# A change to a kernel

A Trainium2 kernel in raw Bass. Each change is traced through the code before it is run; then its result is given, and at the end why.

## The inputs

From the reference program:

~~~python
kernel_name = 'mk_gnn_ffn_d2_gnn_r8_8cd1f0'
~~~

The reference program's inputs, by name, type and shape:

~~~text
x: float32 [6250, 256]
src: int32 [206250]
dst: int32 [206250]
L0_gnn_W: float32 [256, 256]
L0_gnn_a_left: float32 [8, 32]
L0_gnn_a_right: float32 [8, 32]
L0_ffn_W_gat: float32 [256, 16]
L0_ffn_att_src: float32 [4, 4]
L0_ffn_att_dst: float32 [4, 4]
L0_ffn_b_gat: float32 [16]
L0_ffn_ln_gamma: float32 [16]
L0_ffn_ln_beta: float32 [16]
L0_ffn_W1: float32 [4, 256, 512]
L0_ffn_b1: float32 [4, 512]
L0_ffn_W2: float32 [4, 512, 256]
L0_ffn_b2: float32 [4, 256]
L0_ffn_edge_index: int32 [2, 131072]
L1_gnn_weight: float32 [4, 256, 64]
L1_gnn_att_src: float32 [1, 4, 64]
L1_gnn_att_dst: float32 [1, 4, 64]
L1_gnn_bias: float32 [256]
L1_ffn_router_w: float32 [8, 256]
L1_ffn_w1: float32 [8, 682, 256]
L1_ffn_w2: float32 [8, 256, 682]
L1_ffn_w3: float32 [8, 682, 256]
~~~

## The kernel

This version passes the check below. Parts that the changes do not touch are left out, as marked.

~~~python
from contextlib import ExitStack
import concourse.bass as bass
from concourse import mybir
ALU = mybir.AluOpType
ACT = mybir.ActivationFunctionType
AX = mybir.AxisListType
F32 = mybir.dt.float32
I32 = mybir.dt.int32
ds = bass.ds
P = 128
N = 6250
D = 256
NT = 49
NR = NT * P
NTP = 50
NP = NTP * P
# ... lines 17 to 27 left out
WB = 4
# ... lines 29 to 35 left out
    def __init__(self, name, E, F, RS):
        self.name, self.E, self.F, self.RS = name, E, F, RS
        self.RING, self.RU = RS // SLOTS, RS // UNIT
        self.total = P * F
        self.rows = self.total // ROW + 2
        self.max_slots = E + E // P + NT * (CH + 2 * UNIT) + 3 * RS
class Scope:
    def __init__(self, nc, tag, keep=None):
        self.nc, self.tag, self.st, self.sems = nc, tag, ExitStack(), []
        self.keep = keep or self.st
    def __enter__(self):
        return self
    def __exit__(self, *a):
        if self.sems and a[0] is None:
            for x in self.sems:
                self.nc.gpsimd.sem_clear(x)
            self.nc.all_engine_barrier()
        return self.st.__exit__(*a)
    def sb(self, name, shape, dt=F32):
        return self.st.enter_context(self.nc.sbuf_tensor(f"{self.tag}_{name}", shape, dt))
    def ps(self, name, shape, dt=F32):
        return self.st.enter_context(self.nc.psum_tensor(f"{self.tag}_{name}", shape, dt))
    def sem(self, name):
        self.sems.append(self.st.enter_context(self.nc.semaphore(f"{self.tag}_{name}")))
        return self.sems[-1]
    def pool_sem(self, name):
        return self.keep.enter_context(self.nc.semaphore(f"{self.tag}_{name}"))
class Count:
    def __init__(self, sem, base=0):
        self.sem, self.base, self.n = sem, base, 0
    def inc(self, ins, by=1):
        ins.then_inc(self.sem, by)
        self.n += by
        return ins
    def wait(self, eng):
        eng.wait_ge(self.sem, self.base + self.n)
    def link(self, eng, ins):
        self.inc(ins)
        self.wait(eng)
# ... lines 75 to 92 left out
        self.bufs, self.turned, self.sign, self.ident = bufs, turned, sign, ident
        self.cmp_done, self.in_psum, self.copied = cmp_done, turned_in_psum, copied
        self.at = []
# ... lines 96 to 177 left out
class ListSort:
    def __init__(self, cfg, key, payload, clamp, words, firsts, copies):
        self.cfg, self.key, self.payload, self.clamp = cfg, key, payload, clamp
        self.words, self.firsts, self.copies = words, firsts, copies
    def allocate(self, s, S, turned=None):
# ... lines 183 to 187 left out
        self.ids_ready, self.stored, self.ids_stored = s.sem("ids_ready"), s.sem("stored"), s.sem("ids_stored")
# ... lines 189 to 191 left out
    def load(self, eng):
        F, E = self.cfg.F, self.cfg.E
        full, rest = E // F, E % F
# ... lines 195 to 200 left out
    def store(self, nc, eng):
        F = self.cfg.F
# ... lines 203 to 236 left out
            def _(sp):
                ls.load(sp)
                ls.store(nc, sp)
                ls.wait_words(sp)
            @block.vector
            def _(dve):
                ls.clear(dve)
                ls.pack(dve)
                ls.so.vector(dve)
                ls.separate(dve)
            @block.tensor
            def _(pe):
                ls.so.tensor(pe)
            @block.scalar
            def _(act):
                ls.so.scalar(act)
# ... lines 253 to 255 left out
def rank_nodes(nc, ls, starts, inv, info, ell, S, after=None, done=0, storing=False, beside=None, zero=None):
# ... lines 257 to 259 left out
    U, NG = 7, NT // 7
# ... lines 261 to 264 left out
    with Scope(nc, f"rank{cfg.name}", S["keep"]) as s:
# ... lines 266 to 295 left out
        ridx, win, slots = s.sb("ridx", [P, 1], I32), s.sb("win", [P, ROW], I32), s.sb("slots", [P, WIN], I32)
        wshift, wpick = s.sb("wshift", [P, WIN + 8]), [s.sb(f"wpick{i}", [P, WIN + 8]) for i in range(2)]
        empty = s.sb("empty", [P, 2 * cfg.RS], I32)
        made, loaded, searched, qready = s.sem("made"), s.sem("loaded"), s.sem("searched"), s.sem("qready")
        got_row = [s.pool_sem(f"got_row{i}") for i in range(2)]
        counted, startd, st_stored, near_made = s.sem("counted"), s.sem("startd"), s.sem("st_stored"), s.sem("near_made")
# ... lines 302 to 306 left out
        info_done, info_stored, sp_passed, act_passed, self_stored = s.sem("info_done"), s.sem("info_stored"), s.sem("sp_passed"), s.sem("act_passed"), s.sem("self_stored")
        win_step, win_ready, win_full, win_stored, pool_passed, empty_done, stage_stored = [s.sem(n) for n in
            ("win_step", "win_ready", "win_full", "win_stored", "pool_passed", "empty_done", "stage_stored")]
# ... lines 310 to 325 left out
        with nc.Block() as block:
            @block.sync
            def _(sp):
# ... lines 329 to 353 left out
                with sp.Fori(0, left) as i:
# ... lines 355 to 362 left out
                    with sp.Fori(0, n) as w:
                        sp.wait_ge(win_full, w0 + w + 1)
                        sp.sem_inc(sp_passed, 1)
                        sp.dma_start(ell[:, ds(nc.s_assert_within(c0 + (w * WIN + 1), 0, cfg.max_slots - WIN, skip_runtime_bounds_check_because="a window's slots lie within the list's"), WIN)],
                                     slots[:, :]).then_inc(win_stored, 16)
                        sp.wait_ge(win_stored, (w0 + w + 1) * 16)
                        sp.sem_inc(sp_passed, 1)
                last = sp.value_load(inf[0:1, I_C0 + NT:I_C0 + NT + 1], min_val=1, max_val=cfg.max_slots - 2 * cfg.RS)
                sp.wait_ge(made, 5)
                sp.dma_start(ell[:, ds(last, 2 * cfg.RS)], empty[:, :]).then_inc(empty_done, 16)
                sp.wait_ge(empty_done, 16)
                if beside:
                    beside.last_sync(sp)
# ... lines 376 to 381 stand in the diff
                          allow_small_or_imprecise_dtypes=True).then_inc(made, 1)
                pool.memset(empty[:, :], DUMMY).then_inc(made, 1)
                pool.memset(stage[:, :], DUMMY).then_inc(made, 1)
                rows = words.rearrange("(r c) -> r c", c=COARSE)
                if beside:
                    beside.gpsimd(pool, 0)
                pool.wait_ge(qready, 1)
                for i in range(2 * NSEARCH):
                    if i >= 2:
                        pool.wait_ge(counted, (i - 1) * HALF)
                    for v in range(HALF):
                        t = i * HALF + v
                        pool.indirect_dma_start(out=row[i % 2][:, v * COARSE:(v + 1) * COARSE], out_offset=None, in_=rows,
                                                in_offset=bass.IndirectOffsetOnAxis(ap=qi[:, t:t + 1], axis=0)).then_inc(got_row[i % 2], 16)
                if beside:
                    beside.gpsimd(pool, 1)
                def starts_of(g):
                    for t in range(g * U, g * U + U):
                        pool.indirect_dma_start(out=start_g[:, t:t + 1], out_offset=None, in_=starts.rearrange("(n a) -> n a", a=1),
                                                in_offset=bass.IndirectOffsetOnAxis(ap=node_i[:, R0 + t:R0 + t + 1], axis=0)).then_inc(got_start[g % 2], 16)
                def windows_of(g):
# ... lines 403 to 405 left out
                    for u in range(U):
                        pool.indirect_dma_start(out=wide[g % 2][:, u * ROW:(u + 1) * ROW], out_offset=None, in_=copies.rearrange("c (r w) -> (c r) w", w=ROW),
                                                in_offset=bass.IndirectOffsetOnAxis(ap=widx[:, g * U + u:g * U + u + 1], axis=0)).then_inc(got_wide[g % 2], 16)
                def ranks_of(g):
                    for t in range(g * U, g * U + U):
                        pool.indirect_dma_start(out=inv.rearrange("(n a) -> n a", a=1), in_=rank_i[:, t:t + 1], in_offset=None,
                                                out_offset=bass.IndirectOffsetOnAxis(ap=node_i[:, R0 + t:R0 + t + 1], axis=0)).then_inc(inv_set, 16)
# ... lines 413 to 440 left out
            def _(dve):
# ... lines 442 to 554 left out
                def take(g):
# ... lines 556 to 560 left out
                    for k, (by, n) in enumerate(((4, 66), (2, 64), (1, 63))):
# ... lines 562 to 564 left out
                        ins = dve.tensor_tensor(dst[:, :, 0:n], src[:, :, 0:n], shift[:, :, 0:n], ALU.add)
# ... lines 566 to 679 left out
    S = {"ident": outer.sb("ident", [P, P]), "sign": outer.sb("sign", [P, 8]), "keep": outer.st}
# ... lines 681 to 683 left out
        made, step = s.sem("made"), s.sem("step")
        with nc.Block() as block:
            @block.gpsimd
            def _(pool):
                pool.memset(S["ident"][:, :], 0.0).then_inc(made, 1)
                pool.iota(pi[:, :], [[0, 1]], base=0, channel_multiplier=1).then_inc(made, 1)
                pool.wait_ge(made, 2)
                pool.affine_select(out=S["ident"][:, :], in_=S["ident"][:, :], compare_op=ALU.not_equal, fill=1.0, base=0,
                                   pattern=[[-1, P]], channel_multiplier=1).then_inc(made, 1)
            @block.vector
            def _(dve):
                dve.wait_ge(made, 3)
                st = Count(step)
                st.link(dve, dve.tensor_scalar(sh[:, :], pi[:, :], 1, None, ALU.logical_shift_left))
                st.link(dve, dve.tensor_tensor(sh[:, :], sh[:, :], pi[:, :], ALU.bitwise_xor))
                for r in range(8):
                    st.inc(dve.tensor_scalar(g[:, r:r + 1], sh[:, :], r, 1, ALU.logical_shift_right, ALU.bitwise_and))
                st.wait(dve)
                st.link(dve, dve.tensor_copy(gf[:, :], g[:, :]))
                st.link(dve, dve.tensor_scalar(S["sign"][:, :], gf[:, :], -2.0, 1.0, ALU.mult, ALU.add))
    return S
class Stream:
    def __init__(self, nc, s, cfg, RW, table, ell, info):
        self.nc, self.cfg, self.RW, self.table, self.ell, self.info = nc, cfg, RW, table, ell, info
        self.inf = s.sb("info", [1, INFO], I32)
        self.idx = [s.sb(f"idx{i}", [P, SLOTS], I32) for i in range(cfg.RING)]
        self.ring = s.sb("ring", [P, cfg.RS * RW])
        self.info_in, self.start_pool, self.ready, self.taken = s.sem("info_in"), s.sem("start_pool"), s.sem("ready"), s.sem("taken")
        self.idx_in = [s.sem(f"idx_in{i}") for i in range(cfg.RING)]
        self.got = [s.pool_sem(f"got{i}") for i in range(cfg.RING)]
        self.sp_passed, self.dve_passed, self.act_passed = s.sem("sp_passed"), s.sem("dve_passed"), s.sem("act_passed")
# ... lines 715 to 760 left out
    def __init__(self, parts=()):
        self.parts = parts
        self.cuts = []
        for ls, lo, hi, first, last in parts:
            n = last - first
            self.cuts.append([lo + (hi - lo) * i // n for i in range(n + 1)])
# ... lines 767 to 772 left out
        for ls, lo, hi, first, last in self.parts:
# ... lines 774 to 776 left out
        for ls, lo, hi, first, last in self.parts:
# ... lines 778 to 780 left out
        for (ls, lo, hi, first, last), cut in zip(self.parts, self.cuts):
# ... lines 782 to 788 left out
        for (ls, lo, hi, first, last), cut in zip(self.parts, self.cuts):
# ... lines 790 to 792 left out
        for (ls, lo, hi, first, last), cut in zip(self.parts, self.cuts):
# ... lines 794 to 798 left out
        for ls, lo, hi, first, last in self.parts:
# ... lines 800 to 817 left out
        st = Stream(nc, s, cfg, RW, table, ell, info)
        ring, taken = st.ring, st.taken
# ... lines 820 to 824 left out
        const, tstep, added, cstep, tail = s.sem("const"), s.sem("tstep"), s.sem("added"), s.sem("cstep"), s.sem("tail")
        scored, probs, blank, used = s.sem("scored"), s.sem("probs"), s.sem("blank"), s.sem("used")
# ... lines 827 to 831 left out
            def _(sp):
                st.sync(sp)
            @block.gpsimd
            def _(pool):
                st.gpsimd(pool)
# ... lines 837 to 978 left out
        st = Stream(nc, s, cfg, RW, table, ell, info)
        ring, taken = st.ring, st.taken
        er, m, bm, mn = s.sb("er", [P, H]), s.sb("m", [P, H]), s.sb("bm", [P, H]), s.sb("mn", [P, H])
        chunk, score, negs = s.sb("chunk", [P, (SJ + 2 * UNIT) * RW]), s.sb("score", [P, SC + H]), s.sb("negs", [P, (SJ + 2 * UNIT) * H])
        weighted, summed = s.sb("weighted", [P, SJ * CW]), s.sb("summed", [P, CW])
# ... lines 984 to 991 left out
            def _(sp):
                st.sync(sp)
            @block.gpsimd
            def _(pool):
                st.gpsimd(pool)
# ... lines 997 to 1080 left out
            def _(pe):
                pe.wait_ge(ffn.weights_in, ffn.nweights * 16)
                with pe.Fori(0, NTP // 2) as b:
                    ffn.tensor(pe, b)
# ... lines 1085 to 1120 left out
    EX, HID, TB = 4, 512, 2
    def __init__(self, xt, w1, b1, w2, b2, y, S):
        self.xt_d, self.w1_d, self.b1_d, self.w2_d, self.b2_d, self.y_d, self.S = xt, w1, b1, w2, b2, y, S
    def allocate(self, nc, s):
        EX, HID = self.EX, self.HID
        self.nc = nc
        self.xt = s.sb("xt", [P, 2 * 2 * P])
        self.w1 = s.sb("w1", [P, EX * 2 * HID])
        self.w2 = s.sb("w2", [P, EX * 4 * D])
        self.b1, self.b2 = s.sb("b1", [P, EX * 4]), s.sb("b2", [P, EX * D])
        self.ht = s.sb("ht", [P, EX * 4 * 2 * P])
        self.ysb = s.sb("ysb", [P, 2 * EX * D])
        self.hp, self.yp = s.ps("hp", [P, self.TB * 4 * P]), s.ps("yp", [P, 2 * EX * D])
        self.weights_in, self.xt_in, self.h_made, self.gelu = s.sem("weights_in"), s.sem("xt_in"), s.sem("h_made"), s.sem("gelu")
        self.y_made, self.y_copied, self.y_stored, self.xt_used = [s.sem(n) for n in ("y_made", "y_copied", "y_stored", "xt_used")]
# ... lines 1136 to 1167 left out
        W = self.EX * D
# ... lines 1169 to 1173 left out
        HID = self.HID
# ... lines 1175 to 1203 left out
U = 5
ROUNDS = NTP // U
HT = NTP // 2
def choose(dve, st, score, E, tri, work, prob):
    gt, eq, rank, keep, mx = work
# ... lines 1209 to 1220 left out
    def __init__(self, nc, k, H, C, x_in, x_out, table, weights, agg=None, inv=None, extra=None):
        self.nc, self.k, self.H, self.C, self.W = nc, k, H, C, H * C + 2 * H if k < 3 else EX
        self.x_in, self.x_out, self.table, self.weights, self.agg, self.inv, self.extra = x_in, x_out, table, weights, agg, inv, extra
        self.steps = ROUNDS + 2
    def allocate(self, s, S):
        k, W = self.k, self.W
        self.ident = S["ident"]
        self.x = [s.sb(f"x{i}", [P, U * D]) for i in range(self.XB)]
        self.xn, self.xt = [s.sb(f"xn{i}", [P, U * D]) for i in range(2)], [s.sb(f"xt{i}", [P, U * D]) for i in range(2)]
# ... lines 1230 to 1244 left out
        self.st = Count(self.step)
# ... lines 1246 to 1278 left out
        k, wc3, weights, w_in = self.k, self.wc3, self.weights, self.w_in
# ... lines 1280 to 1353 left out
        k, H, C, wc3, st = self.k, self.H, self.C, self.wc3, self.st
# ... lines 1355 to 1365 left out
        for kc in range(2 if k < 3 else 0):
# ... lines 1367 to 1371 left out
        st = self.st
# ... lines 1373 to 1376 left out
        keep = self.keep[:, :, :]
# ... lines 1378 to 1405 left out
        st, z, keep = self.st, self.z, self.keep[:, :, :]
# ... lines 1407 to 1414 left out
        st.inc(dve.tensor_copy(self.extra["rank"][:, a:b, :], self.rank[:, :, :]))
# ... lines 1416 to 1423 left out
        st.link(dve, dve.tensor_tensor(self.extra["gate"][:, a:b, :], prob, all_columns(z), ALU.mult))
# ... lines 1425 to 1429 left out
        k, st = self.k, self.st
# ... lines 1431 to 1472 left out
        k, W = self.k, self.W
# ... lines 1474 to 1513 left out
        k, W = self.k, self.W
# ... lines 1515 to 1548 left out
            def _(sp):
                dn.first_sync(sp)
                for j in range(dn.steps):
                    dn.sync(sp, j)
                dn.last_sync(sp)
            @block.gpsimd
            def _(pool):
                dn.gpsimd(pool, 0)
                dn.gpsimd(pool, 1)
            @block.vector
            def _(dve):
                dn.first_vector(dve)
                for j in range(dn.steps):
                    dn.vector(dve, j)
                    if j == HT // U + 2:
                        dn.gate(dve, 0)
                dn.gate(dve, 1)
            @block.tensor
            def _(pe):
                for j in range(dn.steps):
                    dn.tensor(pe, j)
            @block.scalar
            def _(act):
                for j in range(dn.steps):
                    dn.scalar(act, j)
                    if j == HT // U + 2:
                        dn.gate_scalar(act, 0)
                dn.gate_scalar(act, 1)
def prepare(nc, x, x0, tables, zeroed, S):
    with Scope(nc, "prep") as s:
# ... lines 1579 to 1581 left out
        cleared, filled, stored, step = s.sem("cleared"), s.sem("filled"), s.sem("stored"), s.sem("step")
        rest = N - (NT - 1) * P
        n = 0
        with nc.Block() as block:
            @block.vector
            def _(dve):
                dve.memset(z[:, :], 0.0).then_inc(cleared, 1)
                st = Count(step)
                for e, (t, H) in zip(empty, tables):
                    RW = t.shape[1]
                    st.link(dve, dve.memset(e[:, :], 0.0))
                    st.link(dve, dve.memset(e[:, RW - 2 * H:RW - H], NEG))
                dve.sem_inc(filled, 1)
            @block.sync
            def _(sp):
# ... lines 1597 to 1607 left out
                sp.wait_ge(filled, 1)
                for e, (t, H) in zip(empty, tables):
                    st.inc(sp.dma_start(t[DUMMY:DUMMY + 1, :], e[:, :]), 16)
                st.wait(sp)
EX = 8
HID = 682
HJ = 6
# ... lines 1615 to 1637 stand in the diff
        self.w1, self.w2, self.w3, self.w13t, self.w2t, self.ident = w1, w2, w3, w13t, w2t, ident
        self.parts = 3 * EX
        self.segs = [(0, 1)] + [(1 + i * 4, 4) for i in range((NT - 1) // 4)]
# ... lines 1641 to 1671 left out
    def turn(self, pe, p):
        e, q = p // 3, p % 3
        piece = [P] * (HJ - 1) + [HR]
# ... lines 1675 to 1677 left out
        if q < 2:
            for kc in range(2):
                for j, m in enumerate(piece):
                    at = kc * self.KC + j * P
                    mm = pe.transpose(self.ps[:, at:at + m], self.n13[q][0:m, j * D + kc * P:j * D + (kc + 1) * P], self.ident[0:m, 0:m])
        else:
            for j, m in enumerate(piece):
                for c in range(2):
                    mm = pe.transpose(self.ps[0:m, j * D + c * P:j * D + (c + 1) * P], self.n2[:, c * HID + j * P:c * HID + j * P + m], self.ident[:, :])
        mm.then_inc(self.turned, 1)
    def keep(self, act, p):
        e, q = p // 3, p % 3
        act.wait_ge(self.turned, p + 1)
        if q < 2:
# ... lines 1692 to 1695 left out
            if q == 1:
                act.wait_ge(self.kept, e * 4 + 2)
                act.dma_start(self.w13t[e], self.t13[:, :]).then_inc(self.t13_stored, 16)
        else:
# ... lines 1700 to 1704 left out
            act.dma_start(self.w2t[e, :, 0:5 * D], self.t2[:, 0:5 * D]).then_inc(self.t2_stored, 16)
            act.dma_start(self.w2t[e, 0:HR, 5 * D:6 * D], self.t2[0:HR, 5 * D:6 * D]).then_inc(self.t2_stored, 16)
        if e + 1 < EX:
            self.load(act, e + 1, q)
    def end_scalar(self, act):
# ... lines 1710 to 1716 stand in the diff
        real, fake, below, ones = s.sb("real", [P, NTP]), s.sb("fake", [P, NTP]), s.sb("below", [P, P]), s.sb("ones", [P, P])
        sel, run, per = s.sb("sel", [P, EX, NTP]), s.sb("run", [P, EX, NTP]), s.sb("per", [P, EX])
        sums = s.ps("sums", [P, 2 * EX])
        tiles_i, tiles, ends, base = s.sb("tiles_i", [P, EX], I32), s.sb("tiles", [P, EX]), s.sb("ends", [P, EX]), s.sb("base", [P, EX])
# ... lines 1721 to 1730 stand in the diff
            def _(act):
                w13, w2, w_in = R["w13"], R["w2"], R["w_in"]
                for e in range(EX):
                    act.dma_start(w13[:, e * W13:(e + 1) * W13], w13t[e, :, :]).then_inc(w_in, 16)
                    act.dma_start(w2[:, e * W2:e * W2 + 5 * D], w2t[e, :, 0:5 * D]).then_inc(w_in, 16)
                    act.dma_start(w2[0:HR, e * W2 + 5 * D:(e + 1) * W2], w2t[e, 0:HR, 5 * D:6 * D]).then_inc(w_in, 16)
                act.wait_ge(w_in, EX * 48)
            @block.gpsimd
            def _(pool):
                pool.iota(node[:, :], [[P, NTP]], base=0, channel_multiplier=1).then_inc(made, 1)
                for c in range(2):
# ... lines 1742 to 1763 stand in the diff
                pe.matmul(sums[:, 0:EX], below[:, :], per[:, :], start=True, stop=True)
                pe.matmul(sums[:, EX:2 * EX], ones[:, :], per[:, :], start=True, stop=True).then_inc(summed, 1)
            @block.vector
            def _(dve):
                st = Count(step)
                dve.wait_ge(made, 5)
# ... lines 1770 to 1775 stand in the diff
                st.inc(dve.tensor_copy(tau[:, :], tau_i[:, :]))
                st.link(dve, dve.tensor_scalar(prod[:, :, :], rk[:, :, :], 1.5, None, ALU.is_lt))
                st.link(dve, dve.tensor_tensor(sel[:, :, :].rearrange("p e t -> p t e"), prod[:, :, :], real[:, :].unsqueeze(2).to_broadcast([P, NTP, EX]), ALU.mult))
# ... lines 1779 to 1782 left out
                dve.sem_inc(counted, 1)
                dve.wait_ge(summed, 1)
# ... lines 1785 to 1788 left out
                st.link(dve, dve.tensor_tensor(base[:, :], ends[:, :], tiles[:, :], ALU.subtract))
                st.link(dve, dve.tensor_scalar(base[:, :], base[:, :], float(P), -1.0, ALU.mult, ALU.add))
# ... lines 1791 to 1847 stand in the diff
                    for kc in range(2):
                        for c in range(4):
# ... lines 1850 to 1949 stand in the diff
    lists = [
        (Cfg("0", 206250, 2048, 96), a["dst"], a["src"], None, 8, 32),
        (Cfg("1", 131072, 1024, 96), a["L0_ffn_edge_index"][1], a["L0_ffn_edge_index"][0], N - 1, 4, 4),
        (Cfg("2", 206250, 2048, 96), a["src"], a["dst"], None, 4, 64),
    ]
    x0, x1, x2, x3 = [dram(nc, f"x{i}", (NP, D)) for i in range(4)]
    xt1 = dram(nc, "xt1", (NTP, P, 2 * P))
    y1 = dram(nc, "y1", (NP, 4 * D))
    tabs, outs, invs, infos, ells, starts = [], [], [], [], [], []
    for i, (cfg, key, payload, clamp, H, C) in enumerate(lists):
        RW = H * C + 2 * H
# ... lines 1961 to 1966 left out
    with Scope(nc, "all") as outer:
        S = constants(nc, outer)
        prepare(nc, a["x"], x0, [(tabs[i], lists[i][4]) for i in range(3)], [o[NR:NP, :] for o in outs], S)
        sorts = [ListSort(cfg, key, payload, clamp, dram(nc, f"words{i}", (cfg.total,)), dram(nc, f"firsts{i}", (cfg.total // COARSE,)),
# ... lines 1971 to 1977 stand in the diff
        dense = [
            DenseBeside(nc, 0, 8, 32, x0, None, tabs[0],
# ... lines 1980 to 1983 left out
            DenseBeside(nc, 2, 4, 64, x1, x2, tabs[2],
                        {"w": a["L1_gnn_weight"], "neigh": a["L1_gnn_att_dst"].rearrange("a h c -> a (h c)"), "mine": a["L1_gnn_att_src"].rearrange("a h c -> a (h c)"),
                         "gamma": a["L0_ffn_ln_gamma"], "beta": a["L0_ffn_ln_beta"], "b_gat": a["L0_ffn_b_gat"]},
                        agg=outs[1], inv=invs[1], extra={"y": y1}),
        ]
# ... lines 1989 to 1995 stand in the diff
                sorts[1].allocate(soon, S)
                share = Beside([(sorts[1], 0, len(sorts[1].so.steps), 0, 17), (sorts[2], 0, EARLY, 17, len(SEGS))])
                aggregate(nc, lists[0][0], 8, 32, tabs[0], infos[0], ells[0], outs[0], True, S, share, SEGS)
            rank(1, after=sorts[2], done=EARLY, beside=dense[1])
        ffn = SmallExperts(xt1, a["L0_ffn_W1"], a["L0_ffn_b1"], a["L0_ffn_W2"], a["L0_ffn_b2"], y1, S)
        aggregate_small(nc, lists[1][0], 4, 4, tabs[1], infos[1], ells[1], outs[1], S, ffn)
        rank(2, beside=dense[2])
# ... lines 2003 to 2016 stand in the diff
def kernel(**inputs):
    import numpy as np
# ... lines 2019 to 2031 left out
~~~

## The check

Each version is built for the chip and then run in the instruction-level simulator with its race detector on. The run must end, and the outputs must be finite and agree with the reference within bounds. A version can fail by a data race, a semaphore race, a deadlock, NaN or inf, wrong values, a read of memory that it has not written, or a refusal by the build. The simulator fills memory that was never written with NaN and refuses most reads of bytes that still belong to an earlier tile. The race detector takes semaphore waits and drains, with what follows from them, as order. Queue order serves between TensorE's matmuls and transposes, except in the row-tile case below; on another engine it does not order a compute instruction's write after an earlier compute instruction's read, whatever the distance. It also counts as data races, when nothing orders them, two engines on one PSUM bank and 32-partition quadrant, reads included; two matmuls from different row tiles of one tiling mode into one bank and quadrant; and two Pool instructions in which different Q7 cores both read or both write the same 16 partitions, the cores being counted from each operand's start partition. A wait on an engine's compute instruction covers its earlier compute instructions. Most reads of SBUF or PSUM bytes last written under another tensor's name are refused, padding included.

## Change 1, to the kernel above

~~~diff
--- before.py
+++ after.py
@@ -376,6 +376,8 @@
             @block.gpsimd
             def _(pool):
                 pool.iota(thr_i, [[P, NTP]], base=0, channel_multiplier=1).then_inc(made, 1)
+                if zero:
+                    zero.gpsimd(pool)
                 pool.iota(vrow_i[:, :], [[1, P]], base=0, channel_multiplier=P).then_inc(made, 1)
                 pool.iota(rank_i[:, :], [[P, NTP]], base=0, channel_multiplier=1).then_inc(made, 1)
                 pool.iota(iota_w[:, :], [[1, SW - 1]], base=0, channel_multiplier=0,
@@ -1615,23 +1617,26 @@
 HR = HID - 5 * P
 MT = (2 * N + EX * (P - 1)) // P
 SPARE = MT * P
-SLOT_ROWS = SPARE + 4 * P
-class ExpertRowsZero:
-    def __init__(self, xe, ye):
-        self.xe, self.ye = xe, ye
+LT = MT + 4
+class EmptySlots:
+    def __init__(self, slots):
+        self.slots = slots
     def allocate(self, s):
-        self.z = s.sb("z", [P, 7 * D])
-        self.zeroed, self.zeros_stored = s.sem("zeroed"), s.sem("zeros_stored")
+        self.entry, self.dest = s.sb("entry", [P, LT, 4], I32), s.sb("dest", [P, LT], I32)
+        self.made, self.filled, self.slots_stored = s.sem("dest_made"), s.sem("filled"), s.sem("slots_stored")
+    def gpsimd(self, pool):
+        pool.iota(self.dest[:, :], [[0, LT]], base=2 * NP, channel_multiplier=1).then_inc(self.made, 1)
     def vector(self, dve):
-        dve.memset(self.z[:, :], 0.0).then_inc(self.zeroed, 1)
+        fl = Count(self.filled)
+        fl.link(dve, dve.memset(self.entry[:, :, :], NP - 1))
+        fl.inc(dve.memset(self.entry[:, :, 2], 0))
+        dve.wait_ge(self.made, 1)
+        fl.inc(dve.tensor_copy(self.entry[:, :, 1], self.dest[:, :]))
     def scalar(self, act):
-        act.wait_ge(self.zeroed, 1)
-        with act.Fori(0, MT // 7) as i:
-            act.dma_start(self.xe[ds(i * (7 * P), 7 * P), :].rearrange("(p a) d -> p (a d)", p=P), self.z[:, :]).then_inc(self.zeros_stored, 16)
-        for rows in (self.xe, self.ye):
-            act.dma_start(rows[SPARE:SLOT_ROWS, :].rearrange("(p a) d -> p (a d)", p=P), self.z[:, 0:4 * D]).then_inc(self.zeros_stored, 16)
+        act.wait_ge(self.filled, 3)
+        act.dma_start(self.slots.rearrange("(p t) w -> p (t w)", t=LT), self.entry[:, :, :].rearrange("p t w -> p (t w)")).then_inc(self.slots_stored, 16)
     def end_scalar(self, act):
-        act.wait_ge(self.zeros_stored, (MT // 7 + 2) * 16)
+        act.wait_ge(self.slots_stored, 16)
 class WeightTurns:
     KC = 6 * P
     def __init__(self, w1, w2, w3, w13t, w2t, ident):
@@ -1710,7 +1715,7 @@
         act.wait_ge(self.t13_stored, EX * 16)
         act.wait_ge(self.t2_stored, EX * 32)
 W13, W2 = 4 * HID, HJ * D
-def dispatch(nc, xn3, xe, w13t, w2t, R, S):
+def dispatch(nc, slots, w13t, w2t, R, S):
     with Scope(nc, "dispatch", S["keep"]) as s:
         node, spare, tau_i = s.sb("node", [P, NTP], I32), s.sb("spare", [P, 2, NTP], I32), s.sb("tau_i", [1, MT + 1], I32)
         pq = s.sb("pq", [P, P], I32)
@@ -1721,10 +1726,10 @@
         one8 = s.sb("one8", [P, EX])
         is_k, prod, posf = s.sb("is_k", [P, NTP, EX]), s.sb("prod", [P, NTP, EX]), s.sb("posf", [P, NTP])
         cmp, tef, tau = s.sb("cmp", [1, MT + 1, EX]), s.sb("tef", [1, MT + 1]), s.sb("tau", [1, MT + 1])
-        pos5 = s.sb("pos5", [P, 2, U], I32)
-        rows = s.sb("rows", [P, 2 * U * D])
-        made, step, counted, summed, ready, loaded, used, sp_passed, pool_passed, set5 = [s.sem(n) for n in
-            ("made", "step", "counted", "summed", "ready", "loaded", "used", "sp_passed", "pool_passed", "set5")]
+        pos_i, lane, where = s.sb("pos_i", [P, NTP], I32), s.sb("lane", [P, NTP], I32), s.sb("where", [P, 2, NTP], I32)
+        entry = s.sb("entry", [P, 2, NTP, 4], I32)
+        gates = entry[:, :, :, :].bitcast(F32)
+        made, step, counted, summed, placed = [s.sem(n) for n in ("made", "step", "counted", "summed", "placed")]
         scattered = s.pool_sem("scattered")
         with nc.Block() as block:
             @block.scalar
@@ -1742,22 +1747,12 @@
                     pool.iota(spare[:, c, :], [[2 * P, NTP]], base=SPARE - 2 * P * (NT - 1) + c * P, channel_multiplier=1).then_inc(made, 1)
                 pool.iota(tau_i[:, :], [[1, MT + 1]], base=0, channel_multiplier=0).then_inc(made, 1)
                 pool.iota(pq[:, :], [[1, P]], base=0, channel_multiplier=-1).then_inc(made, 1)
-                with pool.Fori(0, ROUNDS) as i:
-                    pool.wait_ge(set5, i * 2 + 2)
-                    pool.wait_ge(loaded, i * 16 + 16)
-                    pool.sem_inc(pool_passed, 1)
-                    for u in range(U):
-                        for c in range(2):
-                            pool.indirect_dma_start(out=xe, in_=rows[:, u * D:(u + 1) * D], in_offset=None,
-                                                    out_offset=bass.IndirectOffsetOnAxis(ap=pos5[:, c, u:u + 1], axis=0)).then_inc(scattered, 16)
-                pool.wait_ge(scattered, ROUNDS * 2 * U * 16)
-            @block.sync
-            def _(sp):
-                with sp.Fori(0, ROUNDS) as i:
-                    sp.wait_ge(scattered, i * (2 * U * 16))
-                    sp.sem_inc(sp_passed, 1)
-                    sp.dma_start(rows[:, 0:U * D].rearrange("p (u d) -> p u d", u=U), xn3[ds(i * (U * P), U * P), :].rearrange("(u p) d -> p u d", p=P)).then_inc(loaded, 16)
-                sp.wait_ge(loaded, ROUNDS * 16)
+                for c in range(2):
+                    pool.wait_ge(placed, c + 1)
+                    for t in range(NTP):
+                        pool.indirect_dma_start(out=slots, in_=entry[:, c, t, :], in_offset=None,
+                                                out_offset=bass.IndirectOffsetOnAxis(ap=where[:, c, t:t + 1], axis=0)).then_inc(scattered, 16)
+                pool.wait_ge(scattered, 2 * NTP * 16)
             @block.tensor
             def _(pe):
                 pe.wait_ge(counted, 1)
@@ -1770,6 +1765,7 @@
                 rk = R["rank"]
                 st.inc(dve.memset(ones[:, :], 1.0))
                 st.inc(dve.memset(one8[:, :], 1.0))
+                st.inc(dve.memset(entry[:, :, :, :], 0))
                 st.inc(dve.tensor_scalar(below[:, :], pq[:, :], 0.5, None, ALU.is_gt))
                 st.inc(dve.tensor_scalar(real[:, :], node[:, :], float(N), None, ALU.is_lt))
                 st.inc(dve.tensor_scalar(fake[:, :], node[:, :], float(N), None, ALU.is_ge))
@@ -1791,57 +1787,69 @@
                 st.link(dve, dve.tensor_tensor(base[:, :], base[:, :], sums[:, 0:EX], ALU.add))
                 st.link(dve, dve.tensor_tensor(run[:, :, :], run[:, :, :], base[:, :].unsqueeze(2).to_broadcast([P, EX, NTP]), ALU.add))
                 for c in range(2):
+                    st.inc(dve.tensor_copy(entry[:, c, :, 0], node[:, :]))
+                    st.inc(dve.tensor_scalar(entry[:, c, :, 1], node[:, :], float(c * NP), None, ALU.add))
                     st.link(dve, dve.tensor_scalar(is_k[:, :, :], rk[:, :, :], float(c), None, ALU.is_equal))
                     st.link(dve, dve.tensor_tensor(prod[:, :, :], run[:, :, :].rearrange("p e t -> p t e"), is_k[:, :, :], ALU.mult))
                     st.link(dve, dve.tensor_reduce(posf[:, :], prod[:, :, :], AX.X, ALU.add))
                     st.link(dve, dve.tensor_tensor(posf[:, :], posf[:, :], real[:, :], ALU.mult))
                     st.link(dve, dve.tensor_tensor(prod[:, :, 0], spare[:, c, :], fake[:, :], ALU.mult))
-                    st.link(dve, dve.tensor_tensor(R["pos"][:, c, :], posf[:, :], prod[:, :, 0], ALU.add))
+                    st.link(dve, dve.tensor_tensor(pos_i[:, :], posf[:, :], prod[:, :, 0], ALU.add))
+                    st.inc(dve.tensor_scalar(lane[:, :], pos_i[:, :], P - 1, None, ALU.bitwise_and))
+                    st.link(dve, dve.tensor_scalar(pos_i[:, :], pos_i[:, :], 7, None, ALU.logical_shift_right))
+                    st.inc(dve.scalar_tensor_tensor(out=where[:, c, :], in0=lane[:, :], scalar=float(LT), in1=pos_i[:, :], op0=ALU.mult, op1=ALU.add))
                     st.link(dve, dve.tensor_tensor(prod[:, :, :], R["gate"][:, :, :], is_k[:, :, :], ALU.mult))
-                    st.link(dve, dve.tensor_reduce(R["g"][:, c, :], prod[:, :, :], AX.X, ALU.add))
+                    st.link(dve, dve.tensor_reduce(gates[:, c, :, 2], prod[:, :, :], AX.X, ALU.add))
+                    dve.sem_inc(placed, 1)
                 st.link(dve, dve.tensor_tensor(cmp[:, :, :], tau[:, :].unsqueeze(2).to_broadcast([1, MT + 1, EX]),
                                                ends[0:1, :].unsqueeze(1).to_broadcast([1, MT + 1, EX]), ALU.is_ge))
                 st.link(dve, dve.tensor_reduce(tef[:, :], cmp[:, :, :], AX.X, ALU.add))
                 st.link(dve, dve.tensor_scalar(R["expert"][:, :], tef[:, :], float(EX - 1), None, ALU.min))
-                with dve.Fori(0, ROUNDS) as i:
-                    dve.wait_ge(scattered, i * (2 * U * 16))
-                    dve.tensor_copy(pos5[:, 0, :], R["pos"][:, 0, ds(i * U, U)]).then_inc(set5, 1)
-                    dve.tensor_copy(pos5[:, 1, :], R["pos"][:, 1, ds(i * U, U)]).then_inc(set5, 1)
-def experts(nc, xe, ye, R, S):
+def experts(nc, xn, slots, yc, R, S):
     HC = HID // 2
+    B = 3
     with Scope(nc, "experts", S["keep"]) as s:
         w13, w2 = R["w13"], R["w2"]
-        x, xt = s.sb("x", [P, D]), s.sb("xt", [P, D])
-        sg, h, ht, ysb = s.sb("sg", [P, HID]), s.sb("h", [P, HID]), s.sb("ht", [P, HJ * P]), s.sb("ysb", [P, D])
+        lst = s.sb("list", [P, LT * 4], I32)
+        gate = lst[:, :].bitcast(F32)
+        x, ysb = [s.sb(f"x{b}", [P, D]) for b in range(B)], [s.sb(f"ysb{b}", [P, D]) for b in range(B)]
+        xt, sg, h, ht = s.sb("xt", [P, D]), s.sb("sg", [P, HID]), s.sb("h", [P, HID]), s.sb("ht", [P, HJ * P])
         xp, hp, htp, yp = s.ps("xp", [P, 512]), s.ps("hp", [P, 4 * 512]), s.ps("htp", [P, 2 * 512]), s.ps("yp", [P, 512])
-        x_in, x_turned, xt_made, hidden, silu, h_made, h_turned, ht_made, y_made, y_copied, stored, sp_passed = [s.sem(n) for n in
-            ("x_in", "x_turned", "xt_made", "hidden", "silu", "h_made", "h_turned", "ht_made", "y_made", "y_copied", "stored", "sp_passed")]
+        list_in, x_turned, xt_made, hidden, silu, h_made, h_turned, ht_made, y_made, y_copied = [s.sem(n) for n in
+            ("list_in", "x_turned", "xt_made", "hidden", "silu", "h_made", "h_turned", "ht_made", "y_made", "y_copied")]
+        x_in, scattered = [s.pool_sem(f"x_in{b}") for b in range(B)], [s.pool_sem(f"y_scattered{b}") for b in range(B)]
         hp3 = hp[:, :].rearrange("p (c n) -> p c n", c=4)
         piece = [P] * (HJ - 1) + [HR]
         with nc.Block() as block:
             @block.sync
             def _(sp):
-                sp.dma_start(x[:, :], xe[0:P, :]).then_inc(x_in, 16)
-                sp.wait_ge(x_turned, 1)
-                sp.dma_start(x[:, :], xe[P:2 * P, :]).then_inc(x_in, 16)
-                with sp.Fori(0, MT - 1) as t:
-                    sp.wait_ge(x_turned, t + 2)
-                    sp.sem_inc(sp_passed, 1)
-                    sp.dma_start(x[:, :], xe[ds((t + 2) * P, P), :]).then_inc(x_in, 16)
-                    sp.wait_ge(y_copied, t + 1)
-                    sp.sem_inc(sp_passed, 1)
-                    sp.dma_start(ye[ds(t * P, P), :], ysb[:, :]).then_inc(stored, 16)
-                sp.wait_ge(y_copied, MT)
-                sp.dma_start(ye[(MT - 1) * P:MT * P, :], ysb[:, :]).then_inc(stored, 16)
-                sp.wait_ge(stored, MT * 16)
-                sp.wait_ge(x_in, (MT + 1) * 16)
+                sp.dma_start(lst[:, :], slots.rearrange("(p t) w -> p (t w)", t=LT)).then_inc(list_in, 16)
+                sp.wait_ge(list_in, 16)
+            @block.gpsimd
+            def _(pool):
+                pool.wait_ge(list_in, 16)
+                def scatter(t):
+                    pool.wait_ge(y_copied, t + 1)
+                    pool.indirect_dma_start(out=yc, in_=ysb[t % B][:, :], in_offset=None,
+                                            out_offset=bass.IndirectOffsetOnAxis(ap=lst[:, t * 4 + 1:t * 4 + 2], axis=0)).then_inc(scattered[t % B], 16)
+                for t in range(MT + 1):
+                    if t >= B:
+                        pool.wait_ge(x_turned, t - B + 1)
+                    pool.indirect_dma_start(out=x[t % B][:, :], out_offset=None, in_=xn,
+                                            in_offset=bass.IndirectOffsetOnAxis(ap=lst[:, t * 4:t * 4 + 1], axis=0)).then_inc(x_in[t % B], 16)
+                    if t >= B:
+                        scatter(t - B)
+                for t in range(MT + 1 - B, MT):
+                    scatter(t)
+                for b in range(B):
+                    pool.wait_ge(scattered[b], MT // B * 16)
             @block.tensor
             def _(pe):
-                def turn_x(t):
-                    pe.wait_ge(x_in, t * 16 + 16)
+                def turn_x(t, b, n):
+                    pe.wait_ge(x_in[b], n * 16)
                     pe.wait_ge(xt_made, t)
                     for kc in range(2):
-                        mm = pe.transpose(xp[:, kc * P:(kc + 1) * P], x[:, kc * P:(kc + 1) * P], S["ident"][:, :])
+                        mm = pe.transpose(xp[:, kc * P:(kc + 1) * P], x[b][:, kc * P:(kc + 1) * P], S["ident"][:, :])
                     mm.then_inc(x_turned, 1)
                 def up(t, at):
                     pe.wait_ge(xt_made, t + 1)
@@ -1850,100 +1858,95 @@
                             rhs = w13[:, ds(at * W13 + (kc * 2 * HID + c * HC), HC)]
                             mm = pe.matmul(hp3[:, c, 0:HC], xt[:, kc * P:(kc + 1) * P], rhs, start=(kc == 0), stop=(kc == 1))
                     mm.then_inc(hidden, 1)
-                turn_x(0)
+                turn_x(0, 0, 1)
                 first = pe.value_load(R["expert"][0:1, 0:1], min_val=0, max_val=EX - 1)
                 up(0, first)
-                with pe.Fori(0, MT) as t:
-                    e = pe.value_load(R["expert"][0:1, ds(t, 1)], min_val=0, max_val=EX - 1)
-                    nxt = pe.value_load(R["expert"][0:1, ds(t + 1, 1)], min_val=0, max_val=EX - 1)
-                    turn_x(t + 1)
-                    pe.wait_ge(h_made, t + 1)
-                    pe.wait_ge(ht_made, t * 2)
-                    for j, m in enumerate(piece):
-                        mm = pe.transpose(htp[0:m, j * P:(j + 1) * P], h[:, j * P:j * P + m], S["ident"][:, :])
-                    mm.then_inc(h_turned, 1)
-                    up(t + 1, nxt)
-                    pe.wait_ge(ht_made, t * 2 + 2)
-                    pe.wait_ge(y_copied, t)
-                    for j, m in enumerate(piece):
-                        mm = pe.matmul(yp[:, 0:D], ht[0:m, j * P:(j + 1) * P], w2[0:m, ds(e * W2 + j * D, D)], start=(j == 0), stop=(j == HJ - 1))
-                    mm.then_inc(y_made, 1)
+                with pe.Fori(0, MT // B) as i:
+                    for b in range(B):
+                        t = i * B + b
+                        e = pe.value_load(R["expert"][0:1, ds(t, 1)], min_val=0, max_val=EX - 1)
+                        nxt = pe.value_load(R["expert"][0:1, ds(t + 1, 1)], min_val=0, max_val=EX - 1)
+                        turn_x(t + 1, (b + 1) % B, i + (2 if b == B - 1 else 1))
+                        pe.wait_ge(h_made, t + 1)
+                        pe.wait_ge(ht_made, t * 2)
+                        for j, m in enumerate(piece):
+                            mm = pe.transpose(htp[0:m, j * P:(j + 1) * P], h[:, j * P:j * P + m], S["ident"][:, :])
+                        mm.then_inc(h_turned, 1)
+                        up(t + 1, nxt)
+                        pe.wait_ge(ht_made, t * 2 + 2)
+                        pe.wait_ge(y_copied, t)
+                        for j, m in enumerate(piece):
+                            mm = pe.matmul(yp[:, 0:D], ht[0:m, j * P:(j + 1) * P], w2[0:m, ds(e * W2 + j * D, D)], start=(j == 0), stop=(j == HJ - 1))
+                        mm.then_inc(y_made, 1)
             @block.scalar
             def _(act):
                 def copy_x(t):
                     act.wait_ge(x_turned, t + 1)
                     act.wait_ge(hidden, t)
                     act.activation(xt[:, :], xp[:, 0:D], ACT.Copy).then_inc(xt_made, 1)
-                copy_x(0)
-                with act.Fori(0, MT) as t:
+                def gated(t):
                     act.wait_ge(hidden, t + 1)
                     act.activation(sg[:, :].rearrange("p (c n) -> p c n", c=2), hp3[:, 0:2, 0:HC], ACT.Silu).then_inc(silu, 1)
+                copy_x(0)
+                gated(0)
+                with act.Fori(0, MT) as t:
                     copy_x(t + 1)
                     act.wait_ge(y_made, t)
                     act.wait_ge(h_turned, t + 1)
                     act.activation(ht[:, 0:5 * P], htp[:, 0:5 * P], ACT.Copy).then_inc(ht_made, 1)
                     act.activation(ht[0:HR, 5 * P:], htp[0:HR, 5 * P:6 * P], ACT.Copy).then_inc(ht_made, 1)
+                    gated(t + 1)
             @block.vector
             def _(dve):
-                with dve.Fori(0, MT) as t:
+                def multiply(t):
                     dve.wait_ge(silu, t + 1)
                     dve.wait_ge(h_turned, t)
                     dve.tensor_tensor(h[:, :].rearrange("p (c n) -> p c n", c=2), sg[:, :].rearrange("p (c n) -> p c n", c=2),
                                       hp3[:, 2:4, 0:HC], ALU.mult).then_inc(h_made, 1)
+                dve.wait_ge(list_in, 16)
+                def step(t, b, stores):
+                    multiply(t + 1)
                     dve.wait_ge(y_made, t + 1)
-                    dve.wait_ge(stored, t * 16)
-                    dve.tensor_copy(ysb[:, :], yp[:, 0:D]).then_inc(y_copied, 1)
-def combine(nc, x3, ye, out, R, S):
-    with Scope(nc, "combine", S["keep"]) as s:
-        pos5 = s.sb("pos5", [P, 2, U], I32)
-        x, y = s.sb("x", [P, U * D]), s.sb("y", [P, 2 * U * D])
-        set5, x_in, step, done, stored, sp_passed, pool_passed = [s.sem(n) for n in ("set5", "x_in", "step", "done", "stored", "sp_passed", "pool_passed")]
-        got = s.pool_sem("got")
-        x3v = x[:, :].rearrange("p (u d) -> p u d", u=U)
-        whole = ROUNDS - 1
+                    if stores is not None:
+                        dve.wait_ge(scattered[b], stores * 16)
+                    dve.tensor_scalar(ysb[b][:, :], yp[:, 0:D], gate[:, ds(t * 4 + 2, 1)], None, ALU.mult).then_inc(y_copied, 1)
+                multiply(0)
+                for b in range(B):
+                    step(b, b, None)
+                with dve.Fori(0, MT // B - 1) as i:
+                    for b in range(B):
+                        step(i * B + (b + B), b, i + 1)
+def finish(nc, x3, yc, out, S):
+    A, Q = 50, 5
+    L = N // A
+    W = A // Q * D
+    with Scope(nc, "finish", S["keep"]) as s:
+        x, y0, y1 = [s.sb(n, [L, A * D]) for n in ("x", "y0", "y1")]
+        came, added, done, stored = [s.sem(f"came{q}") for q in range(Q)], s.sem("added"), s.sem("done"), s.sem("stored")
+        def rows(t):
+            return t.rearrange("(p a) d -> p (a d)", p=L)
         with nc.Block() as block:
+            @block.scalar
+            def _(act):
+                for q in range(Q):
+                    act.dma_start(y0[:, q * W:(q + 1) * W], rows(yc[0:N, :])[:, q * W:(q + 1) * W]).then_inc(came[q], 16)
+                    act.dma_start(y1[:, q * W:(q + 1) * W], rows(yc[NP:NP + N, :])[:, q * W:(q + 1) * W]).then_inc(came[q], 16)
             @block.sync
             def _(sp):
-                with sp.Fori(0, whole) as i:
-                    sp.wait_ge(stored, i * 16)
-                    sp.sem_inc(sp_passed, 1)
-                    sp.dma_start(x3v, x3[ds(i * (U * P), U * P), :].rearrange("(u p) d -> p u d", p=P)).then_inc(x_in, 16)
-                    sp.wait_ge(done, i + 1)
-                    sp.sem_inc(sp_passed, 1)
-                    sp.dma_start(out[ds(i * (U * P), U * P), :].rearrange("(u p) d -> p u d", p=P), x3v).then_inc(stored, 16)
-                sp.wait_ge(stored, whole * 16)
-                sp.dma_start(x3v, x3[whole * U * P:NP, :].rearrange("(u p) d -> p u d", p=P)).then_inc(x_in, 16)
-                sp.wait_ge(done, ROUNDS)
-                full = NT - 1 - whole * U
-                r0 = whole * U * P
-                sp.dma_start(out[r0:r0 + full * P, :].rearrange("(u p) d -> p u d", p=P), x3v[:, 0:full, :]).then_inc(stored, 16)
-                sp.dma_start(out[(NT - 1) * P:N, :], x[0:N - (NT - 1) * P, full * D:(full + 1) * D]).then_inc(stored, 16)
-                sp.wait_ge(stored, (whole + 2) * 16)
-            @block.gpsimd
-            def _(pool):
-                with pool.Fori(0, ROUNDS) as i:
-                    pool.wait_ge(set5, i * 2 + 2)
-                    pool.sem_inc(pool_passed, 1)
-                    for c in range(2):
-                        for u in range(U):
-                            at = (c * U + u) * D
-                            pool.indirect_dma_start(out=y[:, at:at + D], out_offset=None, in_=ye,
-                                                    in_offset=bass.IndirectOffsetOnAxis(ap=pos5[:, c, u:u + 1], axis=0)).then_inc(got, 16)
+                for q in range(Q):
+                    sp.dma_start(x[:, q * W:(q + 1) * W], rows(x3[0:N, :])[:, q * W:(q + 1) * W]).then_inc(came[q], 16)
+                for q in range(Q):
+                    sp.wait_ge(done, q + 1)
+                    sp.dma_start(rows(out)[:, q * W:(q + 1) * W], x[:, q * W:(q + 1) * W]).then_inc(stored, 16)
+                sp.wait_ge(stored, Q * 16)
             @block.vector
             def _(dve):
-                with dve.Fori(0, ROUNDS) as i:
-                    dve.wait_ge(step, i * (2 * U))
-                    dve.tensor_copy(pos5[:, 0, :], R["pos"][:, 0, ds(i * U, U)]).then_inc(set5, 1)
-                    dve.tensor_copy(pos5[:, 1, :], R["pos"][:, 1, ds(i * U, U)]).then_inc(set5, 1)
-                    dve.wait_ge(x_in, i * 16 + 16)
-                    dve.wait_ge(got, i * (2 * U * 16) + 2 * U * 16)
-                    for c in range(2):
-                        for u in range(U):
-                            at = (c * U + u) * D
-                            dve.scalar_tensor_tensor(out=x3v[:, u, :], in0=y[:, at:at + D], scalar=R["g"][:, c, ds(i * U + u, 1)], in1=x3v[:, u, :],
-                                                     op0=ALU.mult, op1=ALU.add).then_inc(step, 1)
-                        dve.wait_ge(step, i * (2 * U) + (c + 1) * U)
-                    dve.sem_inc(done, 1)
+                for q in range(Q):
+                    a, b = q * W, (q + 1) * W
+                    dve.wait_ge(came[q], 48)
+                    dve.tensor_tensor(y0[:, a:b], y0[:, a:b], y1[:, a:b], ALU.add).then_inc(added, 1)
+                    dve.wait_ge(added, q + 1)
+                    dve.tensor_tensor(x[:, a:b], x[:, a:b], y0[:, a:b], ALU.add).then_inc(done, 1)
 def dram(nc, name, shape, dt=F32):
     return nc.dram_tensor(name, shape, dt, kind="Internal").ap()
 def build(nc, a, out):
@@ -1971,7 +1974,7 @@
                           dram(nc, f"copies{i}", (COPIES, cfg.rows * ROW), I32))
                  for i, (cfg, key, payload, clamp, H, C) in enumerate(lists)]
         w13t, w2t = dram(nc, "w13t", (EX, P, 4 * HID)), dram(nc, "w2t", (EX, P, HJ * D))
-        xe, ye = dram(nc, "xe", (SLOT_ROWS, D)), dram(nc, "ye", (SLOT_ROWS, D))
+        slots, yc = dram(nc, "slots", (P * LT, 4), I32), dram(nc, "yc", (2 * NP + P, D))
         def rank(i, **more):
             ls = sorts[i]
             rank_nodes(nc, ls, starts[i], invs[i], infos[i], ells[i], S, **more)
@@ -1989,7 +1992,7 @@
         with Scope(nc, "first_sort", S["keep"]) as first:
             sorts[0].allocate(first, S)
             sort_first(nc, sorts[0], S)
-            rank(0, storing=True, beside=dense[0], zero=ExpertRowsZero(xe, ye))
+            rank(0, storing=True, beside=dense[0], zero=EmptySlots(slots))
         with Scope(nc, "last_sort", S["keep"]) as later:
             sorts[2].allocate(later, S)
             with Scope(nc, "next_sort", S["keep"]) as soon:
@@ -2003,14 +2006,14 @@
         turns = WeightTurns(a["L1_ffn_w1"], a["L1_ffn_w2"], a["L1_ffn_w3"], w13t, w2t, S["ident"])
         aggregate(nc, lists[2][0], 4, 64, tabs[2], infos[2], ells[2], outs[2], False, S, turns, turns.segs)
         xn3 = dram(nc, "xn3", (NP, D))
-        R = {"rank": outer.sb("rank", [P, NTP, EX]), "gate": outer.sb("gate", [P, NTP, EX]), "pos": outer.sb("pos", [P, 2, NTP], I32),
-             "g": outer.sb("g", [P, 2, NTP]), "expert": outer.sb("expert", [1, MT + 1], I32)}
+        R = {"rank": outer.sb("rank", [P, NTP, EX]), "gate": outer.sb("gate", [P, NTP, EX]), "expert": outer.sb("expert", [1, MT + 1], I32)}
         dense_last(nc, DenseBeside(nc, 3, 0, 0, x2, x3, None, {"w": a["L1_ffn_router_w"], "bias": a["L1_gnn_bias"]},
                                    agg=outs[2], inv=invs[2], extra={"xn": xn3, "rank": R["rank"], "gate": R["gate"]}), S)
-        R.update(w13=outer.sb("w13", [P, EX * W13]), w2=outer.sb("w2", [P, EX * W2]), w_in=outer.sem("w_in"))
-        dispatch(nc, xn3, xe, w13t, w2t, R, S)
-        experts(nc, xe, ye, R, S)
-        combine(nc, x3, ye, out, R, S)
+        with Scope(nc, "mixture", S["keep"]) as mix:
+            R.update(w13=mix.sb("w13", [P, EX * W13]), w2=mix.sb("w2", [P, EX * W2]), w_in=mix.sem("w_in"))
+            dispatch(nc, slots, w13t, w2t, R, S)
+            experts(nc, xn3, slots, yc, R, S)
+        finish(nc, x3, yc, out, S)
 _ORDER = ["x", "src", "dst", "L0_gnn_W", "L0_gnn_a_left", "L0_gnn_a_right", "L0_ffn_W_gat", "L0_ffn_att_src", "L0_ffn_att_dst",
           "L0_ffn_b_gat", "L0_ffn_ln_gamma", "L0_ffn_ln_beta", "L0_ffn_W1", "L0_ffn_b1", "L0_ffn_W2", "L0_ffn_b2", "L0_ffn_edge_index",
           "L1_gnn_weight", "L1_gnn_att_src", "L1_gnn_att_dst", "L1_gnn_bias", "L1_ffn_router_w", "L1_ffn_w1", "L1_ffn_w2", "L1_ffn_w3"]
~~~

### Trace

1. Hunks in order.
- `rank_nodes` Pool block: adds `zero.gpsimd(pool)`, an iota into `dest`, semaphore `dest_made`.
- `EmptySlots` replaces `ExpertRowsZero`: `entry` [P, LT, 4], `dest` [P, LT], semaphores `filled`, `slots_stored`; DRAM `slots`.
- `dispatch`: new `pos_i`, `lane`, `where`, `entry`, `gates`, semaphore `placed`; Pool scatters 4-word entries; the SP block and the `pos5` loop go.
- `experts`: `lst`, triple `x` and `ysb`, per-slot `x_in` and `scattered`; Pool gathers and scatters; PE loop unrolled by 3; `gated` and `multiply` run one tile ahead.
- `finish` replaces `combine`; `build` adds `slots`, `yc` and scope `mixture`.

2. Constants. MT = (12500 + 1016) // 128 = 105, so MT // B = 35 with no remainder. SPARE = 13440, LT = 109, NP = 6400. `slots` has 13952 rows, `yc` 12928.

3. `EmptySlots.gpsimd`. The iota writes `dest` on all 128 partitions and increments its own semaphore, so the counts on `made` are unchanged. Its neighbours write `thr_i` and `vrow_i`, other tensors. Every operand starts at partition 0, so each core keeps its own 16 partitions. `dest` = 12800 + p, rows 12800 to 12927 of `yc`, in range.

4. `EmptySlots.vector`. The full memset is linked (`filled` 1, waited). The memset of word 2 gives 2; the copy into word 1 follows `wait_ge(self.made, 1)` and gives 3. The two write different words. ScalarE waits for `filled` 3, which needs all three increments. The calls of `zero.vector`, `zero.scalar` and `zero.end_scalar` are left out.

5. `dispatch`, VectorE. `memset(entry, 0)` is only `st.inc`, but the link on `tensor_scalar(prod, rk, 1.5, ...)` waits for the whole count before any word is rewritten. In trip c, the two writes of words 0 and 1 are covered by the link on `is_k`. `lane` reads `pos_i`, then the shift rewrites `pos_i` in place with no wait between them.

6. Is that write after a read ordered? The lines are `st.inc(dve.tensor_scalar(lane[:, :], pos_i[:, :], P - 1, None, ALU.bitwise_and))` and next `st.link(dve, dve.tensor_scalar(pos_i[:, :], pos_i[:, :], 7, None, ALU.logical_shift_right))`. `Count.inc` only attaches `then_inc`. `Count.link` increments and waits after its instruction is issued. The last wait before the shift is the link on `tensor_tensor(pos_i, posf, prod[:, :, 0])`, which precedes the `lane` instruction. So nothing lies between the read of `pos_i` and the write of the same 50 words per partition. The check states that queue order off TensorE does not order a write after an earlier read. This is a data race, met at c = 0 on every schedule.

7. Rest of that trip. `where` reads `lane` and `pos_i` after the shift's link; it is covered by the link on the next `prod`, and the next write of `pos_i` lies several links later. `prod` is rewritten after the linked add that read it. `dve.sem_inc(placed, 1)` follows the link on the gate reduce, so Pool's `wait_ge(placed, c + 1)` covers `entry[:, c]` and `where[:, c]`. `scalar_tensor_tensor` has two I32 SBUF inputs starting at partition 0; the Trainium skill page "VectorE: DVE Perf Modes" says integers are converted to fp32, exact below 2^24, and the largest value is 127·109 + 108 = 13951. Whether the builder accepts the strided fp32 output `gates[:, c, :, 2]` the Trainium skill does not say.

8. Spare positions. For t = 48, c = 0: SPARE − 12288 + 12288 + p = 13440 + p, tile 105; for t = 49, c = 1: 13440 + 256 + 128 + p, tile 108. All are below LT and distinct. The 100 scatters give 1600 on `scattered`, which Pool waits for. The removed waits (`set5`, `loaded`, `scattered` on SP and VectorE) guarded only the removed `rows` and `pos5`.

9. `experts`, Pool. Gather t into `x[t % 3]` waits for `x_turned` t − 2, the transposes of tile t − 3, the earlier reader of that slot. PE waits `x_in[b]` n·16: tile 1 is slot 1, n = 1; tile 3 is slot 0, n = 2; tile 105 is i = 34, b = 2, slot 0, n = 36, and slot 0 receives 36 gathers (0, 3, ..., 105). One gather per semaphore is in flight. Scatters 0 to 102 come in the loop, 103 and 104 after, 35 per slot, 560 as waited. Tile 105 holds fake nodes and 106 real-lane entries untouched, word 0 = 6399, a row of `xn3`.

10. Scatter targets. Padding entries in tiles 0 to 104 all name row 12800 + p. Scatters t and t + 1 use different semaphores and Pool does not wait between them, so two neighbouring tiles with padding in the same lane would write one `yc` row unordered; the trailing unused tiles are such a case. This is a second possible race, later than step 6.

11. Run-ahead. `gated(t + 1)` writes `sg` after `wait_ge(h_turned, t + 1)`, which follows PE's wait on `h_made` t + 1, so `multiply(t)` has read `sg`. `multiply(t + 1)` waits `h_turned` t + 1 before rewriting `h`. `up(t + 1)` follows `h_made` t + 1, which covers both readers of `hp`. ScalarE reads banks 0 and 1 of `hp`, VectorE 2 and 3. PSUM is 1 + 4 + 2 + 1 = 8 banks. The last `gated(105)` needs `hidden` 106, given by `up(105)`; `multiply(105)` needs `silu` 106 and `h_turned` 105, both reached. `y_made` t + 1 needs `ht_made` 2t + 2 and `y_copied` t, which do not depend on `multiply(t + 1)`, so no cycle forms. `ysb[b]` is rewritten after `scattered[b]` reaches (i + 1)·16, the scatter of tile t − 3; that scatter follows gather t, which needs only `x_turned` t − 2.

12. Space. `w13` is 8·2728·4 = 87296 bytes and `w2` 8·1536·4 = 49152; `experts` adds about 6 KiB for `x`, `ysb` and `lst`. `finish` takes 3·51200 = 153600 bytes, after `mixture` frees the weights. L = 125, W = 2560.

13. `finish`. Each `came[q]` gets three DMAs and is waited at 48. The second add waits `added`; the store waits `done`. Rows 0 to 6249 and 6400 to 12649 of `yc` are written when each real node has ranks 0 and 1.

14. Weighing. Step 6 is certain on every schedule, in `dispatch`, before the shared padding rows of step 10, which would be of the same kind. No printed line points to a refusal by the build. The forecast is a data race on `pos_i`.

Verdict before the run: it fails with a data race (chance of passing: 6 in 100).

### Result

The version failed with a data race.

~~~text
RaceCondition: Single-core race (core 0)
WRITE(yc) without proper synchronization with prior op WRITE(yc) that updates experts_y_scattered1 to 544, but this WRITE only waited on experts_y_scattered1 >= 528 since its last clear or decrement (111 increments before that are not counted). Both are SDMA packets (numbered per (queue, engine) ring, over the whole run, in the order their producers registered them): prior is packet #5370 on SWDGE queue 0 (qPoolDynamic) engine 4; current is packet #5372 on SWDGE queue 0 (qPoolDynamic) engine 4: same ring (engine 4), but no packet from #5370 up to (not including) #5372 carries DMB or WB, and a  [cut]
Prior Instruction I-50584 :  PL DMACopy out=[dt.float32@yc_set:[[256, 12928], [1, 256]]] in=[dt.float32@experts_ysb1_set:[[256, 128], [1, 256]], dt.int32@experts_list_set+401:[[436, 128], [1, 1]], R[Pool_last_index_50582]] queue=qPoolDynamic mode=Copy oob_is_err=True cce_op=AluOpType.bypass single_packet=False ant_dge_precooked=False  update:S[experts_y_scattered1]+=16
Current Instruction I-50592 :  PL DMACopy out=[dt.float32@yc_set:[[256, 12928], [1, 256]]] in=[dt.float32@experts_ysb2_set:[[256, 128], [1, 256]], dt.int32@experts_list_set+405:[[436, 128], [1, 1]], R[Pool_last_index_50590]] queue=qPoolDynamic mode=Copy oob_is_err=True cce_op=AluOpType.bypass single_packet=False ant_dge_precooked=False  update:S[experts_y_scattered2]+=16
~~~

## Trying a fix

Step 10: the message pairs scatters 100 (`experts_ysb1`, list column 401, 544 = 34·16) and 101 (`experts_ysb2`, 405), with only 528 waited on. The message is cut. Each slot needs its own spare row. Step 6's race, unreported, gets a link under the check's stated rule.

~~~diff
--- before.py
+++ after.py
@@ -1626,5 +1626,5 @@
         self.made, self.filled, self.slots_stored = s.sem("dest_made"), s.sem("filled"), s.sem("slots_stored")
     def gpsimd(self, pool):
-        pool.iota(self.dest[:, :], [[0, LT]], base=2 * NP, channel_multiplier=1).then_inc(self.made, 1)
+        pool.iota(self.dest[:, :], [[1, LT]], base=2 * NP, channel_multiplier=LT).then_inc(self.made, 1)
     def vector(self, dve):
         fl = Count(self.filled)
@@ -1796,5 +1796,5 @@
                     st.link(dve, dve.tensor_tensor(prod[:, :, 0], spare[:, c, :], fake[:, :], ALU.mult))
                     st.link(dve, dve.tensor_tensor(pos_i[:, :], posf[:, :], prod[:, :, 0], ALU.add))
-                    st.inc(dve.tensor_scalar(lane[:, :], pos_i[:, :], P - 1, None, ALU.bitwise_and))
+                    st.link(dve, dve.tensor_scalar(lane[:, :], pos_i[:, :], P - 1, None, ALU.bitwise_and))
                     st.link(dve, dve.tensor_scalar(pos_i[:, :], pos_i[:, :], 7, None, ALU.logical_shift_right))
                     st.inc(dve.scalar_tensor_tensor(out=where[:, c, :], in0=lane[:, :], scalar=float(LT), in1=pos_i[:, :], op0=ALU.mult, op1=ALU.add))
@@ -1975,5 +1975,5 @@
                  for i, (cfg, key, payload, clamp, H, C) in enumerate(lists)]
         w13t, w2t = dram(nc, "w13t", (EX, P, 4 * HID)), dram(nc, "w2t", (EX, P, HJ * D))
-        slots, yc = dram(nc, "slots", (P * LT, 4), I32), dram(nc, "yc", (2 * NP + P, D))
+        slots, yc = dram(nc, "slots", (P * LT, 4), I32), dram(nc, "yc", (2 * NP + P * LT, D))
         def rank(i, **more):
             ls = sorts[i]
~~~

Padding rows become 12800 + 109·p + t, distinct for every lane and tile, at most 26751 in a `yc` of 26752 rows; real nodes keep rows below 12800. Neighbouring scatters then share no row. The link only adds a wait, with the same increments on `step`. `yc` grows to about 27 MB of HBM. The remaining risk is `finish`, which the failed run had not reached; its three-DMA counts and adds look ordered. Chance of passing: 88 in 100.

The patched version passed the check.

The run confirms that distinct dump rows close the race on `yc`; it was not run on a chip. "Each slot needs its own spare row" is too strong: scatter t + 3 already waits, through VectorE, for scatter t, so three rotating rows per lane would do. The link on `lane` is more order than the runs show to be needed: the failing run passed `dispatch` without naming `pos_i`. The patch gives up some HBM.

## Why change 1 failed

Within one ring a later packet's write is not ordered after an earlier packet's write, and across engines nothing is. The Trainium skill page "DMA: Bandwidth & Descriptors" leaves the completion semaphore as the order between two DMAs. Before the change, each plain DMA of `experts` into `ye` wrote its own tile. By the code only the checker objects: `finish` reads rows 0 to 6249 and 6400 to 12649, never the contested ones (chip not run).

The trace in hindsight. The outcome, a data race, was reached by a wrong cause. Step 6 decided the forecast, and the run contradicts "This is a data race, met at c = 0 on every schedule": it went through `dispatch` into `experts` without reporting `pos_i`. No wait is printed between the two lines in the failing version, so why the check accepts them is not shown; the patched version links them and settles nothing there. Step 14 repeats it: "Step 6 is certain on every schedule". Step 10 found the real fault but ranked it second. Its "Pool does not wait between them" is too wide: Pool waits for `y_copied` t + 2 before scatter t + 1, but that wait does not cover scatter t. Step 4 left the calls of `zero.vector`, `zero.scalar` and `zero.end_scalar` open, as they are not printed. The build accepted `gates[:, c, :, 2]`, settling step 7's doubt.

To carry over. When a change writes rows through an index list, check whether two DMAs can write the same row, padding entries included, and if so whether the later one waits, directly or through another engine, for the earlier one's full completion count. For the check, unordered writes to rows that nobody reads still count as a race.
